# A change to a kernel

A Trainium2 kernel in raw Bass. Each change is traced through the code before it is run; then its result is given, and at the end why.

## The inputs

From the reference program:

~~~python
kernel_name = 'mk_decoder_preln_d1_seqx_r8_77fd4f'
~~~

The reference program's inputs, by name, type and shape:

~~~text
x: float32 [8, 128, 128]
ctx_1024: float32 [8, 128, 128]
mask_Bx1xSxS2_bk1: bool [8, 1, 128, 128]
L0_attn_Wq_w: float32 [128, 128]
L0_attn_Wq_b: float32 [128]
L0_attn_Wk_w: float32 [128, 128]
L0_attn_Wk_b: float32 [128]
L0_attn_Wv_w: float32 [128, 128]
L0_attn_Wv_b: float32 [128]
L0_attn_convq_w: float32 [128, 128, 3]
L0_attn_convq_b: float32 [128]
L0_attn_convk_w: float32 [128, 128, 3]
L0_attn_convk_b: float32 [128]
L0_attn_qproj_w: float32 [128, 256]
L0_attn_qproj_b: float32 [128]
L0_attn_kproj_w: float32 [128, 256]
L0_attn_kproj_b: float32 [128]
L0_attn_tau1_w: float32 [256, 1, 3]
L0_attn_tau1_b: float32 [256]
L0_attn_tau2_w: float32 [16, 256, 1]
L0_attn_tau2_b: float32 [16]
L0_attn_del1_w: float32 [256, 1, 3]
L0_attn_del1_b: float32 [256]
L0_attn_del2_w: float32 [16, 256, 1]
L0_attn_del2_b: float32 [16]
L0_attn_out_w: float32 [128, 128]
L0_attn_out_b: float32 [128]
L0_xattn_Wq: float32 [128, 128]
L0_xattn_bq: float32 [128]
L0_xattn_Wk: float32 [128, 128]
L0_xattn_bk: float32 [128]
L0_xattn_Wv: float32 [128, 128]
L0_xattn_bv: float32 [128]
L0_xattn_Wo: float32 [128, 128]
L0_xattn_bo: float32 [128]
L0_ffn_router_w: float32 [64, 128]
L0_ffn_e_bias: float32 [64]
L0_ffn_Wg: float32 [64, 128, 64]
L0_ffn_Wu: float32 [64, 128, 64]
L0_ffn_Wd: float32 [64, 64, 128]
L0_ffn_SWg: float32 [128, 128]
L0_ffn_SWu: float32 [128, 128]
L0_ffn_SWd: float32 [128, 128]
~~~

## The kernel

This version passes the check below. Parts that the changes do not touch are left out, as marked.

~~~python
from contextlib import ExitStack
import concourse.bass as bass
from concourse import mybir
F32 = mybir.dt.float32
F32R = mybir.dt.float32r
F16 = mybir.dt.float16
BF16 = mybir.dt.bfloat16
I32 = mybir.dt.int32
U8 = mybir.dt.uint8
ALU = mybir.AluOpType
ACT = mybir.ActivationFunctionType
AX = mybir.AxisListType
P = 128
B = 8
T = B * P
H, DK = 16, 8
G = 4
J = H // G
HALF = T // 2
E, I = 64, 64
PAIRS = E * I // P
# ... lines 22 to 25 left out
STEPS = 2 * B
S_HI, S_MID, S_LO = 2, 2 + DK, 2 + 2 * DK
PER_HALF = PAIRS + 1
UNITS = 2 * PER_HALF
LAG = 3
RING = 8
FIRST = 4
ROWS = 4
BODY = 8
# ... lines 35 to 48 left out
def decoder_layer(nc, x, ctxT, mask, pack_a, pack_b, w3, rowsd, outT):
    cols_a, n_a = columns(PACK_A)
    cols_b, n_b = columns(PACK_B)
    with ExitStack() as ctx:
# ... lines 53 to 56 left out
        bank = [ctx.enter_context(nc.psum_tensor(f"bank{i}", [P, 512], F32)) for i in range(8)]
# ... lines 58 to 64 left out
        ring = sb("ring", [P, RING, 3, P])
# ... lines 66 to 106 left out
        HB, HE = B // 2, B // 2 * E
        sc = flat_tau[:, 0:2 * HE].rearrange("p (b e) -> p b e", b=B)
        masked, replaced = (flat_tau[:, HE * i:HE * i + HE].rearrange("p (b e) -> p b e", b=HB) for i in (2, 3))
        gcmp = flat_q[:, 0:3 * HE].rearrange("p (i b g f) -> p i b g f", i=3, b=HB, g=GE)
        coef = flat_q[:, 3 * HE:4 * HE].rearrange("p (b e) -> p b e", b=HB)
        sfc = flat_k[:, 0:HE].rearrange("p (b g e) -> p b g e", b=HB, g=GE)
# ... lines 113 to 115 left out
        chl = halves[:, 2 * T:2 * T + HALF].rearrange("p (b a e) -> p b a e", b=HB, a=2)
# ... lines 117 to 123 left out
        whigu, wlogu = (parts[:, 8 * i:8 * i + 8, :].rearrange("p (k m) c -> p k m c", k=4) for i in range(2))
# ... lines 125 to 133 left out
        ld_w = [sem(f"ld_w{i}") for i in range(RING)]
# ... lines 135 to 176 left out
        (scored, maxed, max_split, max_turned, qbd_high, qbd_ready, scoredT, exped, pv_done, o_copied, o_turned, normed,
         on_turned, on_copied, projected, residual) = (sem(n) for n in (
             "scored", "maxed", "max_split", "max_turned", "qbd_high", "qbd_ready", "scoredT", "exped", "pv_done", "o_copied",
             "o_turned", "normed", "on_turned", "on_copied", "projected", "residual"))
        logits_done = sem("logits_done")
        scores_ready = sem("scores_ready")
# ... lines 183 to 190 left out
        xhi_ready = sem("xhi_ready")
        xlo_ready = sem("xlo_ready")
        x3T_ready = sem("x3T_ready")
        whigu_ready = sem("whigu_ready")
        wlogu_ready = sem("wlogu_ready")
# ... lines 196 to 216 left out
            def link(ins):
                ins.then_inc(step, 1)
                count[0] += 1
                eng.wait_ge(step, count[0])
            return link, count
        def normalise(eng, link, n, lo, hi, fused):
            v, y, a, vh = (nwt[:, i, lo:hi] for i in range(4))
            eng.wait_ge(stats_ready, B * n + hi)
            link(eng.tensor_scalar(v, mv[:, lo:hi, 1], EPS, None, ALU.add))
            link(eng.tensor_scalar(vh, v, -0.5, None, ALU.mult))
            link(eng.tensor_scalar(y.bitcast(I32), v.bitcast(I32), -0.5, RSQRT_MAGIC, ALU.mult, ALU.add))
            for _ in range(3):
                link(eng.tensor_tensor(a, vh, y, ALU.mult))
                link(eng.tensor_tensor(a, a, y, ALU.mult))
                if fused:
                    link(eng.scalar_tensor_tensor(out=y, in0=a, scalar=1.5, in1=y, op0=ALU.add, op1=ALU.mult))
                else:
                    link(eng.tensor_scalar(a, a, 1.5, None, ALU.add))
# ... lines 235 to 237 left out
            for b in range(lo, hi):
                eng.tensor_scalar(xn[:, b, :], xres[:, b, :], mv[:, b, 0:1], nwt[:, 1, b:b + 1],
                                  ALU.subtract, ALU.mult).then_inc(xn_ready, 1)
        def add_bias(eng, bias, lo, hi, done):
            eng.wait_ge(xn_ready, done)
            eng.tensor_tensor(xres[:, lo:hi, :], xres[:, lo:hi, :],
                              bias.unsqueeze(1).broadcast_to([P, hi - lo, P]), ALU.add).then_inc(bias_added, 1)
        def wait(eng, signal, value):
            if not isinstance(value, int) or value > 0:
# ... lines 247 to 253 left out
        def spread_in(it, k):
            before = k // ROWS - 1 - (1 if k > PER_HALF and k % ROWS == PER_HALF % ROWS else 0)
            return 16 * (BODY // ROWS) * it + (16 * before + 16)
        def over_units(eng, body, last, first=0):
            n = first
            for start, trips in LOOPS:
                if n <= start:
                    for k in range(n, start):
                        body(0, k)
                    with eng.Fori(0, trips) as it:
                        for k in range(start, start + BODY):
                            body(it, k)
                    n = start + BODY * trips
# ... lines 267 to 269 left out
        def _(sp):
# ... lines 271 to 276 left out
            for pair in range(RING):
                sp.dma_start(ring[:, pair, :, :], w3v[:, pair, :, :]).then_inc(ld_w[pair], 16)
            sp.wait_ge(rows_ready, 3)
            for s in range(1, STEPS):
# ... lines 281 to 286 left out
            def load(it, k):
                n, pair = BODY * it + k, BODY * it + k % PER_HALF
                if not isinstance(it, int) or n < UNITS:
                    sp.wait_ge(wlogu_ready, n + (1 - RING))
                    sp.wait_ge(wlod_ready, n + (1 - RING))
                    src = w3v[:, pair, :, :] if isinstance(it, int) else w3v[:, bass.ds(pair, 1), :, :]\
                        .rearrange("p o m c -> p (o m) c")
                    sp.dma_start(ring[:, k % RING, :, :], src).then_inc(ld_w[k % RING], 16)
                kc = k - ROWS
                c = kc // PER_HALF
                if kc == PER_HALF + 1:
                    rows_out(1)
                if kc != PER_HALF:
                    sp.wait_ge(h_done, BODY * it + (kc + 1 - ROWS))
                    e0 = 2 * BODY * it + (2 * (kc - PER_HALF * c) - 2)
                    src = rowsd[c, bass.ds(e0, 2), :] if not isinstance(it, int) else rowsd[c, e0:e0 + 2, :]
# ... lines 303 to 309 left out
            over_units(sp, load, UNITS + ROWS, RING)
# ... lines 311 to 315 left out
        def _(pe):
# ... lines 317 to 435 left out
            def scoresT(s, g):
# ... lines 437 to 441 left out
                wait(pe, exped, i - 1)
# ... lines 443 to 447 left out
            def pv(s, g):
                i = G * s + g
                pe.wait_ge(exped, i + 1)
# ... lines 451 to 456 left out
            def turn_out(s):
                pe.wait_ge(o_copied, s + 1)
                wait(pe, residual, s)
                for g in range(G):
                    last = pe.transpose(bank[6][:, P * g:P * g + P], oT[:, g, :], ident)
                last.then_inc(o_turned, 1)
# ... lines 463 to 466 left out
            def project(s):
                pe.wait_ge(on_copied, s + 1)
                mm(bank[6][:, P:2 * P], onT[:, :], A("woT") if s < B else Bw("wo")).then_inc(projected, 1)
# ... lines 470 to 482 left out
                stack(bank[7 - 2 * (g % 2)], 0, qhl, c, g, q_stacked)
            r0, r1 = cols_b["routerT"]
            def router_scores(c, out):
                pe.wait_ge(x3T_ready, c + 1)
                for b in range(4 * c, 4 * c + 4):
                    last = mm(out[:, E * (b % 4):E * (b % 4) + E], xnT[:, b, 1:1 + P], pb[:, r0:r1])
                last.then_inc(logits_done, 1)
            pe.wait_ge(kst_ready, G)
            pe.wait_ge(klo_ready, 3)
            pe.wait_ge(khi_ready, 3)
            scores(0, 0)
            scores(0, 1)
            pe.wait_ge(qst_ready, G)
            for c in range(2):
                values(0, c, bank[6 - 2 * c])
            scores(0, 2)
            scores(0, 3)
            for s in range(STEPS + 1):
                now, ahead = s < STEPS, s + 1 < STEPS
                inputs, making = {6: 0, 10: 1}.get(s), {7: 0, 11: 1}.get(s)
                early = ahead and making is None
                if early:
                    scores(s + 1, 0)
                if now:
                    turn_max(s)
                if early:
                    scores(s + 1, 1)
# ... lines 510 to 516 stand in the diff
                    pe.wait_ge(khi_ready, 4)
                    pe.wait_ge(delta_sum, 1)
                if s == 1:
                    pe.wait_ge(v_copied, 1)
                    pe.wait_ge(bank4_zeroed, 1)
                    pe.wait_ge(values_scaled, 1)
                if s == B - 2:
                    pe.wait_ge(mask_ready, 1)
                if s >= 1:
                    pv(s - 1, 0)
                    pv(s - 1, 1)
                    if early:
# ... lines 529 to 534 stand in the diff
                if now:
                    scoresT(s, 0)
# ... lines 537 to 544 stand in the diff
                    second_stack(making, 1)
                if now:
                    scoresT(s, 2)
                if making is not None:
                    scores(s + 1, 0)
                    second_stack(making, 2)
                    scores(s + 1, 1)
                if now:
# ... lines 553 to 559 stand in the diff
                    scores(s + 1, 3)
                later(s, 3)
                if inputs is not None:
# ... lines 563 to 570 stand in the diff
                pe.wait_ge(residual, B + b + 1)
                pe.matmul(bank[b // 4][:, P * (b % 4):P * (b % 4) + P], xres[:, b, :], ident,
                          start=(b % 4 == 0), stop=False, skip_group_check=True)
            def products(it, k):
                n, c, w, p = BODY * it + k, k // PER_HALF, k % 4, k % 2
                xh, xl = xhl[:, 0, HALF * c:HALF * c + HALF], xhl[:, 1, HALF * c:HALF * c + HALF]
                pe.wait_ge(wlogu_ready, n + 1)
                for m, (out, signal, used) in enumerate((
                        (bank[2 + p], gate_done, silu_done), (bank[4 + p], up_done, gu_done))):
                    wait(pe, used, n + (-1))
                    mm(out[:, :], whigu[:, w, m, :], xh, True, False)
                    mm(out[:, :], whigu[:, w, m, :], xl, False, False)
                    mm(out[:, :], wlogu[:, w, m, :], xh, False, True).then_inc(signal, 1)
            def turn_coefficients(c):
                pe.wait_ge(coef_ready, c + 1)
                for b in range(4):
                    last = pe.transpose(bank[1][0:E, P * b:P * b + P], coef[:, b, :], ident)
                last.then_inc(rowsT_done, 1)
            def turn_parts():
                pe.wait_ge(chl_ready, 1)
                for b in range(4):
                    last = pe.transpose(bank[1][:, :].bitcast(F16)[:, P * b:P * b + P],
                                        chl[:, b, :, :].rearrange("p a e -> p (a e)"), identh[:, :])
                last.then_inc(coefT_done, 1)
            pe.wait_ge(xhi_ready, 1)
            pe.wait_ge(xlo_ready, 1)
            pe.wait_ge(exped, G * STEPS)
            pe.wait_ge(o_copied, STEPS)
            products(0, 0)
            turn_on(STEPS - 1)
            products(0, 1)
            project(STEPS - 1)
            pe.wait_ge(maxed, G * STEPS)
            for b in range(4):
                accumulate_residual(b)
            def unit(it, k):
# ... lines 607 to 619 stand in the diff
                    pe.wait_ge(sel_ready, 1)
                    pe.wait_ge(residual, STEPS)
                    pe.wait_ge(scores_ready, 1)
                if peeled and n == 2:
                    turn_coefficients(0)
                if peeled and n == PER_HALF + 1:
                    pe.wait_ge(rowsT_copied, 2)
                    for b in range(4, B):
                        accumulate_residual(b)
                if peeled and 1 <= n < FIRST:
                    wait(pe, h_done, n - 1)
                    pe.matmul(bank[6 + p][:, :], sel[:, 2 * n - 2:2 * n, :].rearrange("p e i -> p (e i)"),
                              cT, start=True, stop=True).then_inc(coefb_done, 1)
                if not peeled or n >= LAG:
                    kd = k - LAG
                    w = kd % 4
                    pe.wait_ge(wlod_ready, BODY * it + (kd + 1))
                    pe.wait_ge(hlo_ready, BODY * it + (kd + 1))
                    acc, stop = bank[kd // PER_HALF][:, :], peeled and kd % PER_HALF == PER_HALF - 1
                    pe.matmul(acc, whid[:, w, :], hhi[:, w, :], start=False, stop=False, skip_group_check=True)
                    pe.matmul(acc, whid[:, w, :], hlo[:, w, :], start=False, stop=False, skip_group_check=True)
                    pe.matmul(acc, wlod[:, w, :], hhi[:, w, :], start=False, stop=stop,
                              skip_group_check=True).then_inc(down_done, 1)
                if peeled and n == 4:
                    pe.wait_ge(rowsT_copied, 1)
                    turn_inputs(2, 1, bank[1])
                if peeled and n == 6:
                    pe.wait_ge(xhi_ready, 2)
                    router_scores(1, bank[1])
            over_units(pe, unit, UNITS + LAG)
        @block.scalar
        def _(act):
# ... lines 652 to 662 left out
            def first_taps(n, w, bias):
                for r in range(2):
                    w0, b0 = cols_a[w][0] + 3 * r, cols_a[bias][0] + r
                    act.activation(conv[:, 2 * n + r, :, :], xnT[:, :, 0:P], ACT.Identity,
                                   bias=pa[:, b0:b0 + 1], scale=pa[:, w0:w0 + 1]).then_inc(conv_part, 1)
# ... lines 668 to 717 left out
            act.activation(edelta[:, :, :], edelta[:, :, :], ACT.Exp).then_inc(delta_ready, 1)
# ... lines 719 to 727 left out
            def exponential(s, g):
# ... lines 729 to 731 left out
                act.activation(probs[:, i % 8, :, :].rearrange("p j t -> p (j t)"), bank[2 + i % 2][:, :],
                               ACT.Exp, scale=SCALE).then_inc(exped, 1)
# ... lines 734 to 741 left out
            def expert_inputs(c, b):
                act.wait_ge(xT_done, 4 + c + 1)
                act.activation(half(xnT, c, 1), four(b), ACT.Copy).then_inc(x3T_ready, 1)
                act.activation(xhl[:, 0, HALF * c:HALF * c + HALF].rearrange("p (b t) -> p b t", b=4),
                               four(b), ACT.Copy).then_inc(xhi_ready, 1)
            def router_scores(c):
                act.wait_ge(logits_done, c + 1)
                act.activation(sc[:, 4 * c:4 * c + 4, :].rearrange("p b e -> p (b e)"), bank[7 - 6 * c][:, 0:HE],
                               ACT.Sigmoid).then_inc(scores_ready, 1)
            def high_gate_up(it, k):
                act.wait_ge(ld_w[k % RING], loaded(it, k))
                act.activation(whigu[:, k % 4, :, :], ring[:, k % RING, 0:2, :], ACT.Copy).then_inc(whigu_ready, 1)
            def high_down(it, k):
                act.wait_ge(ld_w[k % RING], loaded(it, k))
                act.activation(whid[:, k % 4, :], ring[:, k % RING, 2, :], ACT.Copy).then_inc(whid_ready, 1)
            def second_stacked(c, g):
                act.wait_ge(q_stacked, G * (2 + c) + g + 1)
                act.activation(half(qst[:, g, :, :], c), four(7), ACT.Copy).then_inc(qst_ready, 1)
            def later_stacked(what, n, c, g):
                if what == "q":
                    act.wait_ge(q_stacked, G * c + g + 1)
                    act.activation(half(qst[:, g, :, :], c), four(7), ACT.Copy).then_inc(qst_ready, 1)
                elif what == "k":
                    stacked_keys(n, c, g)
            def later(s, place):
                if (s, place) in PLACES:
                    later_stacked(*LATER[PLACES.index((s, place))])
            for s in range(STEPS + 1):
                inputs, making = {6: 0, 10: 1}.get(s), {7: 0, 11: 1}.get(s)
                if s < STEPS:
                    queries_with_max(s)
                later(s, 0)
                if making is not None:
# ... lines 775 to 780 stand in the diff
                if s < STEPS:
                    exponential(s, 0)
                    exponential(s, 1)
                later(s, 2)
                if making is not None:
                    second_stacked(making, 0)
                if s < STEPS:
                    exponential(s, 2)
                if making is not None:
                    second_stacked(making, 2)
                if s < STEPS:
                    exponential(s, 3)
                later(s, 3)
                if inputs is not None:
# ... lines 795 to 805 stand in the diff
                n, p = BODY * it + k, k % 2
                peeled = isinstance(it, int)
                act.wait_ge(gate_done, n + 1)
                wait(act, gu_done, n + (-1))
                act.activation(sg[:, 4 * p:4 * p + 4, :], four(2 + p), ACT.Silu).then_inc(silu_done, 1)
                if not peeled or 1 <= n < UNITS - 2:
                    wait(act, up_done, n + (-1))
                    high_gate_up(it, k + 2)
                wait(act, down_done, n + (-3))
# ... lines 815 to 824 stand in the diff
                if peeled and n == 4:
                    expert_inputs(1, 1)
                if peeled and n == 6:
                    router_scores(1)
                if peeled and n == UNITS - 1:
                    high_product(it, k)
            def high_product(it, k):
                act.wait_ge(h_done, BODY * it + (k + 1))
                wait(act, down_done, BODY * it + (k - 3))
                act.activation(hhi[:, k % 4, :].rearrange("p (b t) -> p b t", b=4), hx[k % 4],
                               ACT.Copy).then_inc(hhi_ready, 1)
            over_units(act, unit, UNITS)
            for c in range(2):
                act.wait_ge(down_done, PER_HALF * (c + 1))
                act.activation(outs[:, c, :], bank[c][:, :], ACT.Copy).then_inc(out_copied, 1)
        @block.vector
        def _(dve):
            link, steps = chain(dve, dve_step)
            def stats_of(b):
                link(dve.bn_stats(stats[:, b, :], xres[:, b, :]))
                dve.bn_aggr(mv[:, b, :], stats[:, b, :]).then_inc(stats_ready, 1)
            def half(t, c, shift=0):
                return t[:, 4 * c:4 * c + 4, shift:shift + P]
            def four(b):
                return bank[b][:, :].rearrange("p (b t) -> p b t", b=4)
            dve.wait_ge(ld_x, 16)
            for b in range(B):
                dve.bn_stats(stats[:, b, :], xres[:, b, :]).then_inc(dve_step, 1)
# ... lines 853 to 861 left out
            for n, (dst, proj) in enumerate(((foldq, "qp1T"), (foldk, "kp1T"))):
                dve.wait_ge(folded, n + 1)
                link(dve.tensor_copy(dst[:, :, :].rearrange("p k o -> p (k o)"), bank[2 + n][:, 0:3 * P]))
                dve.tensor_tensor(dst[:, 1, :], dst[:, 1, :], A(proj), ALU.add).then_inc(fold_copied, 1)
            for n, bias in enumerate(("qpb", "kpb")):
                dve.tensor_tensor(foldb[:, n:n + 1], bank[4][:, n:n + 1], A(bias), ALU.add).then_inc(fold_copied, 1)
            def later_taps(n, w):
                for r in range(2):
# ... lines 870 to 872 left out
                    link(dve.scalar_tensor_tensor(out=y, in0=xnT[:, :, 1:1 + P], scalar=pa[:, w0 + 1:w0 + 2],
                                                  in1=y, op0=ALU.mult, op1=ALU.add))
                    dve.scalar_tensor_tensor(out=y, in0=xnT[:, :, 2:2 + P], scalar=pa[:, w0 + 2:w0 + 3],
                                             in1=y, op0=ALU.mult, op1=ALU.add).then_inc(conv_done, 1)
# ... lines 877 to 888 left out
            def values(n, c, bias, b0):
                dve.wait_ge(v_done, 2 * n + c + 1)
                for b in range(4 * c, 4 * c + 4):
                    last = dve.tensor_tensor(
                        vs[n][:, b, :, 0:DK],
                        bank[b0][:, P * (b % 4):P * (b % 4) + P].rearrange("p (h d) -> p h d", h=H),
                        bias.rearrange("p (h d) -> p h d", h=H), ALU.add)
                last.then_inc(v_copied, 1)
            for c in range(2):
                dve.wait_ge(q_done, c + 1)
                dve.wait_ge(tau_ready, c + 1)
                dve.scalar_tensor_tensor(out=half(qc, c), in0=four(5 + c), scalar=foldb[:, 0:1], in1=half(tauT, c),
                                         op0=ALU.add, op1=ALU.mult).then_inc(q_ready, 1)
            def low_queries(n, c):
                dve.wait_ge(qhi_ready, 2 * n + c + 1)
                dve.tensor_tensor(half(qhl[:, 1, :, :], c), half(qc, c), half(qhl[:, 0, :, :], c).bitcast(F32),
                                  ALU.subtract).then_inc(qlo_ready, 1)
            def low_keys(n, c, b, bias):
                dve.wait_ge(khi_ready, 2 * n + c + 1)
                dve.scalar_tensor_tensor(out=half(khl[n][:, 1, :, :], c), in0=four(b), scalar=bias,
                                         in1=half(khl[n][:, 0, :, :], c).bitcast(F32), op0=ALU.add,
                                         op1=ALU.subtract).then_inc(klo_ready, 1)
# ... lines 911 to 931 left out
            def split_max(s):
# ... lines 933 to 936 left out
                dve.tensor_tensor(cols[:, :, :, 1:2], rawmax[:, s % 2, :, :].unsqueeze(3), cols[:, :, :, 0:1],
                                  ALU.subtract).then_inc(max_split, 1)
# ... lines 939 to 944 left out
                last.then_inc(qbd_ready, 1)
            def norm(s):
                dve.wait_ge(o_turned, s + 1)
                o = bank[6][:, :].rearrange("p (h c) -> p h c", h=H)
                link(dve.reciprocal(rec[:, :].unsqueeze(2), o[:, :, DK:DK + 1]))
                wait(dve, on_turned, s)
                dve.tensor_tensor(on[:, :, :], o[:, :, 0:DK], rec[:, :].unsqueeze(2).broadcast_to([P, H, DK]),
                                  ALU.mult).then_inc(normed, 1)
            def add_residual(s):
                b = s % B
                dve.wait_ge(projected, s + 1)
                dve.wait_ge(bias_added, 1 if s < B else 2 + b // 4)
                dve.tensor_tensor(xres[:, b, :], xres[:, b, :], bank[6][:, P:2 * P], ALU.add).then_inc(residual, 1)
                dve.wait_ge(residual, s + 1)
                stats_of(b)
            def low_gate_up(it, k):
                dve.wait_ge(whigu_ready, BODY * it + (k + 1))
                dve.tensor_tensor(wlogu[:, k % 4, :, :], ring[:, k % RING, 0:2, :], whigu[:, k % 4, :, :].bitcast(F32),
                                  ALU.subtract).then_inc(wlogu_ready, 1)
            NG = HB * GE
            taken = [HE]
            def scratch(n):
                taken[0] += n
                return flat_k[:, taken[0] - n:taken[0]]
            pairs = lambda w: scratch(NG * w).rearrange("p (n e) -> p n e", e=w)
            a4, b4 = pairs(4), pairs(4)
            rounds = [(w, [pairs(w) for _ in range(4)]) for w in (2, 1)]
            gs, rank, chosen, wsum = scratch(NG).rearrange("p (b g) -> p b g", g=GE), scratch(NG), scratch(NG), scratch(HB)
# ... lines 973 to 978 stand in the diff
            def first_round(c):
                link(dve.tensor_tensor(a4, s8[:, :, 0:4], s8[:, :, 4:8], ALU.max))
                link(dve.tensor_tensor(b4, s8[:, :, 0:4], s8[:, :, 4:8], ALU.min))
            def last_rounds(c):
                hi, lo = a4, b4
                for width, (nh, t1, t2, nl) in rounds:
                    link(dve.tensor_tensor(t1, hi[:, :, 0:width], hi[:, :, width:2 * width], ALU.min))
                    link(dve.tensor_tensor(t2, lo[:, :, 0:width], lo[:, :, width:2 * width], ALU.max))
                    link(dve.tensor_tensor(nh, hi[:, :, 0:width], hi[:, :, width:2 * width], ALU.max))
                    link(dve.tensor_tensor(nl, t1, t2, ALU.max))
                    hi, lo = nh, nl
                link(dve.tensor_tensor(gs, hi[:, :, 0].rearrange("p (b g) -> p b g", g=GE),
                                       lo[:, :, 0].rearrange("p (b g) -> p b g", g=GE), ALU.add))
            f2 = lambda i: gcmp[:, i, :, :, :].rearrange("p b g f -> p b (g f)")
            def compare_groups(c):
                other = gs.unsqueeze(2).broadcast_to([P, HB, GE, GE])
                own = gs.unsqueeze(3).broadcast_to([P, HB, GE, GE])
                link(dve.tensor_tensor(gcmp[:, 0, :, :, :], other, own, ALU.is_gt))
                link(dve.tensor_tensor(gcmp[:, 1, :, :, :], other, own, ALU.is_equal))
            def rank_groups(c):
                dve.wait_ge(ones_ready, 3 + GE)
                lowb = low[:, :, :].rearrange("p g f -> p (g f)").unsqueeze(1).broadcast_to([P, HB, GE * GE])
                link(dve.tensor_tensor(f2(2), f2(1), lowb, ALU.mult))
                link(dve.tensor_tensor(f2(0), f2(0), f2(2), ALU.add))
            def mask_groups(c):
                link(dve.tensor_reduce(rank, gcmp[:, 0, :, :, :].rearrange("p b g f -> p (b g) f"), AX.X, ALU.add))
                link(dve.tensor_scalar(chosen, rank, TOP_GROUPS - 0.5, None, ALU.is_lt))
                link(dve.tensor_tensor(masked[:, :, :].rearrange("p b (g e) -> p (b g) e", g=GE), s8,
                                       chosen.unsqueeze(2).broadcast_to([P, NG, E // GE]), ALU.mult))
            def pick_eight(c):
                for b in range(HB):
                    dve.max(top8[:, b, :], masked[:, b, :]).then_inc(dve_step, 1)
                steps[0] += HB
                dve.wait_ge(dve_step, steps[0])
                for b in range(HB):
                    dve.match_replace(replaced[:, b, :], top8[:, b, :], masked[:, b, :], -3e38).then_inc(dve_step, 1)
                steps[0] += HB
                dve.wait_ge(dve_step, steps[0])
            def keep_scores(c):
                wait(dve, rowsT_done, c)
                link(dve.tensor_tensor(coef[:, :, :], replaced[:, :, :], masked[:, :, :], ALU.not_equal))
                link(dve.tensor_tensor(coef[:, :, :], coef[:, :, :], sc[:, half_of(c), :], ALU.mult))
            def sum_scores(c):
                link(dve.tensor_reduce(wsum, coef[:, :, :], AX.X, ALU.add))
                link(dve.tensor_scalar(wsum, wsum, 1e-20, None, ALU.add))
                link(dve.reciprocal(wsum, wsum))
                link(dve.tensor_scalar(wsum, wsum, ROUTE_SCALE, None, ALU.mult))
            def coefficients(c):
                dve.tensor_tensor(coef[:, :, :], coef[:, :, :], wsum.unsqueeze(2).broadcast_to([P, HB, E]),
                                  ALU.mult).then_inc(coef_ready, 1)
                dve.wait_ge(coef_ready, c + 1)
                if c == 0:
                    link(dve.tensor_copy(chl[:, :, 0, :], coef[:, :, :]))
                    dve.tensor_tensor(chl[:, :, 1, :], coef[:, :, :], chl[:, :, 0, :], ALU.subtract)\
                        .then_inc(chl_ready, 1)
# ... lines 1034 to 1039 left out
            dve.tensor_tensor(edelta[:, :, :], bank[3][:, 0:B * H].rearrange("p (b h) -> p b h", b=B),
                              A("del2b").unsqueeze(1).broadcast_to([P, B, H]), ALU.add).then_inc(delta_sum, 1)
# ... lines 1042 to 1047 left out
            dve.wait_ge(v_copied, 2)
            dve.memset(bank[4][:, :], 0.0).then_inc(bank4_zeroed, 1)
            for s in range(STEPS + 1):
                ahead = s + 1 < STEPS
                early = ahead and s not in (7, 11)
                if s < STEPS:
                    split_max(s)
                if early:
                    maximum(s + 1, 0)
                if s < STEPS:
                    queries_with_max(s)
                if early:
                    maximum(s + 1, 1)
                if s in (2, 3):
                    values(1, s - 2, Bw("bv"), 7)
                if ahead and not early:
                    c = 0 if s == 7 else 1
                    dve.wait_ge(qhi_ready, 3 + c)
                    dve.scalar_tensor_tensor(out=half(qhl[:, 1, :, :], c), in0=four(7), scalar=Bw("bq"),
                                             in1=half(qhl[:, 0, :, :], c).bitcast(F32), op0=ALU.add,
                                             op1=ALU.subtract).then_inc(qlo_ready, 1)
                if s >= 2:
                    add_residual(s - 2)
                if early:
                    maximum(s + 1, 2)
                    maximum(s + 1, 3)
                elif ahead:
                    second_stacked(c, 1)
# ... lines 1076 to 1111 stand in the diff
                    dve.tensor_copy(hx[k % 4], gu[:, 4 * p:4 * p + 4, :]).then_inc(h_done, 1)
                else:
                    if peeled and n < FIRST:
                        dve.wait_ge(coefb_done, n)
                        factor = four(6 + p)
                    else:
# ... lines 1118 to 1123 stand in the diff
                unit(0, k)
                if k in SECOND_ROUTER:
                    SECOND_ROUTER[k](1)
            over_units(dve, unit, UNITS, PER_HALF - 1)
        @block.gpsimd
        def _(pool):
            for t in (xnT, qin, kin):
                pool.memset(t[:, :, 0:1], 0.0).then_inc(pads_ready, 1)
                pool.memset(t[:, :, P + 1:P + 2], 0.0).then_inc(pads_ready, 1)
            pool.memset(kbd[:, :, :, :, :].bitcast(F32), 0.0).then_inc(rows_ready, 1)
            pool.memset(pick[:, :, :, :].bitcast(F32), 0.0).then_inc(rows_ready, 1)
            for v in vs:
                pool.memset(v[:, :, :, DK:DK + 1], 1.0).then_inc(ones_ready, 1)
            pool.memset(negmax[:, :, :], 0.0).then_inc(ones_ready, 1)
            pool.memset(qbd[:, :, :, :, :].bitcast(F32), 0.0).then_inc(rows_ready, 1)
            pool.memset(low[:, :, :], 0.0).then_inc(ones_ready, 1)
            pool.wait_ge(ones_ready, 4)
            for g in range(1, GE):
                pool.memset(low[:, g, 0:g], 1.0).then_inc(ones_ready, 1)
            pool.wait_ge(ld_a, 16)
            add_bias(pool, A("bo"), 0, B, B)
            pool.wait_ge(ld_mask, 16)
            pool.tensor_scalar(maskb[:, :, :], masku[:, :, :], MASKED, None, ALU.mult).then_inc(mask_ready, 1)
            link, steps = chain(pool, pool_step)
            pool.wait_ge(delta_ready, 2)
            pool.wait_ge(v_copied, 2)
            v0 = vs[0][:, :, :, :].rearrange("p b h d -> p (b h) d")
            pool.tensor_tensor(v0, v0, edelta[:, :, :].rearrange("p b h -> p (b h)").unsqueeze(2)
                               .broadcast_to([P, B * H, DK + 1]), ALU.mult).then_inc(values_scaled, 1)
            pool.wait_ge(exped, G)
            pool.wait_ge(qbd_ready, 1)
            pool.wait_ge(bias_added, 1)
            link(pool.tensor_tensor(i2[:, :], ident[:, 0:E], ident[:, E:2 * E], ALU.add))
            pool.tensor_copy(sel[:, :, :], i2[:, 0:SPREAD].unsqueeze(2).broadcast_to([P, SPREAD, I])).then_inc(sel_ready, 1)
            pool.wait_ge(ld_b, 16)
            for c in range(2):
                normalise(pool, link, 1, 4 * c, 4 * c + 4, False)
                add_bias(pool, Bw("bo"), 4 * c, 4 * c + 4, B + 4 * c + 4)
            def low_inputs(c):
                pool.wait_ge(xhi_ready, c + 1)
                pool.wait_ge(x3T_ready, c + 1)
                pool.tensor_tensor(xhl[:, 1, HALF * c:HALF * c + HALF].rearrange("p (b t) -> p b t", b=4),
# ... lines 1166 to 1171 stand in the diff
            def unit(it, k):
                n = BODY * it + k
                pool.wait_ge(whid_ready, n + 1)
                pool.tensor_tensor(wlod[:, k % 4, :], ring[:, k % RING, 2, :], whid[:, k % 4, :].bitcast(F32),
                                   ALU.subtract).then_inc(wlod_ready, 1)
                pool.wait_ge(hhi_ready, n + 1)
                pool.tensor_tensor(hlo[:, k % 4, :].rearrange("p (b t) -> p b t", b=4), hx[k % 4],
                                   hhi[:, k % 4, :].bitcast(F32).rearrange("p (b t) -> p b t", b=4),
                                   ALU.subtract).then_inc(hlo_ready, 1)
                if isinstance(it, int) and n == 5:
                    low_inputs(1)
            over_units(pool, unit, UNITS)
def kernel(**inputs):
    import numpy as np
    import concourse.bacc as bacc
    from concourse.bass_utils import run_bass_kernel_spmd
    a = {k: np.asarray(v) for k, v in inputs.items()}
    att = lambda n: a["L0_attn_" + n]
    xat = lambda n: a["L0_xattn_" + n]
    ffn = lambda n: a["L0_ffn_" + n]
    col = lambda v: v.reshape(P, 1)
    row = lambda v: np.broadcast_to(v.reshape(1, -1), (P, v.size))
    taps = lambda w: w.transpose(0, 2, 1).reshape(P, 3 * P)
    second = lambda w: w.reshape(H, P, 2).transpose(1, 2, 0).reshape(P, 2 * H)
    part_a = dict(
        ident=np.eye(P, dtype=np.float32),
        ones_rows=col(np.float32(np.arange(P) % 32 < 2)), wqT=att("Wq_w").T, wkT=att("Wk_w").T, wvT=att("Wv_w").T,
        cq=taps(att("convq_w")), ck=taps(att("convk_w")),
# ... lines 1200 to 1229 left out
~~~

## The check

Each version is built for the chip and then run in the instruction-level simulator with its race detector on. The run must end, and the outputs must be finite and agree with the reference within bounds. A version can fail by a data race, a semaphore race, a deadlock, NaN or inf, wrong values, a read of memory that it has not written, or a refusal by the build. The simulator fills memory that was never written with NaN and refuses most reads of bytes that still belong to an earlier tile. The race detector takes semaphore waits and drains, with what follows from them, as order. Queue order serves between TensorE's matmuls and transposes, except in the row-tile case below; on another engine it does not order a compute instruction's write after an earlier compute instruction's read, whatever the distance. It also counts as data races, when nothing orders them, two engines on one PSUM bank and 32-partition quadrant, reads included; two matmuls from different row tiles of one tiling mode into one bank and quadrant; and two Pool instructions in which different Q7 cores both read or both write the same 16 partitions, the cores being counted from each operand's start partition. A wait on an engine's compute instruction covers its earlier compute instructions. Most reads of SBUF or PSUM bytes last written under another tensor's name are refused, padding included.

## Change 1, to the kernel above

~~~diff
--- before.py
+++ after.py
@@ -510,7 +510,10 @@
                 later(s, 0)
                 if making is not None:
                     second_queries(making)
-                if s >= 2:
+                if s == STEPS - 1:
+                    pe.wait_ge(xhi_ready, 1)
+                    router_scores(0, bank[7])
+                if s >= 2 and now:
                     project(s - 2)
                 if s == 0:
                     pe.wait_ge(klo_ready, 4)
@@ -529,6 +532,8 @@
                         scores(s + 1, 2)
                     pv(s - 1, 2)
                     pv(s - 1, 3)
+                    if not now:
+                        project(s - 2)
                 elif early:
                     scores(s + 1, 2)
                 later(s, 1)
@@ -537,8 +542,8 @@
                     scoresT(s, 1)
                 if early:
                     scores(s + 1, 3)
-                    if s >= 1:
-                        turn_out(s - 1)
+                if s >= 1 and making is None:
+                    turn_out(s - 1)
                 later(s, 2)
                 if making is not None:
                     second_stack(making, 0)
@@ -553,7 +558,7 @@
                     scoresT(s, 3)
                 if making is not None:
                     second_stack(making, 3)
-                if s >= 1 and not early:
+                if making is not None:
                     turn_out(s - 1)
                 if making is not None:
                     scores(s + 1, 2)
@@ -563,8 +568,6 @@
                     second_inputs(inputs)
                 if s == STEPS - 2:
                     turn_inputs(2, 0, bank[7])
-                if s == STEPS - 1:
-                    router_scores(0, bank[7])
                 if 1 <= s < STEPS:
                     turn_on(s - 1)
             def accumulate_residual(b):
@@ -607,13 +610,14 @@
                 n, p = BODY * it + k, k % 2
                 peeled = isinstance(it, int)
                 if peeled and n == 1:
+                    products(0, 2)
                     turn_parts()
                 if peeled and n == PER_HALF - 1:
                     pe.wait_ge(scores_ready, 2)
                     turn_coefficients(1)
                 if peeled and n == PER_HALF:
                     pe.wait_ge(xlo_ready, 2)
-                if not peeled or 2 <= n < UNITS:
+                if not peeled or LAG <= n < UNITS:
                     products(it, k)
                 if peeled and n == 1:
                     pe.wait_ge(coefT_ready, 1)
@@ -775,6 +779,10 @@
                     act.wait_ge(q_done, 3 + making)
                     act.activation(half(qhl[:, 0, :, :], making), four(7), ACT.Identity, bias=Bw("bq"))\
                         .then_inc(qhi_ready, 1)
+                if s == STEPS - 1:
+                    act.wait_ge(logits_done, 1)
+                    act.activation(sc[:, 0:HB, :], bank[7][:, 0:HE].rearrange("p (b e) -> p b e", b=HB), ACT.Exp,
+                                   scale=-1.0).then_inc(scores_ready, 1)
                 if s >= 1:
                     copy_o(s - 1)
                 later(s, 1)
@@ -795,11 +803,6 @@
                     copy_inputs(1, inputs, 7)
                 if s == STEPS - 2:
                     expert_inputs(0, 7)
-                if s == STEPS - 1:
-                    router_scores(0)
-                    high_gate_up(0, 0)
-                    high_gate_up(0, 1)
-                    high_gate_up(0, 2)
                 if s >= 1:
                     copy_on(s - 1)
             def unit(it, k):
@@ -815,10 +818,10 @@
                 high_down(it, k)
                 if not peeled or n > 0:
                     high_product(it, k - 1)
-                if peeled and n == 0:
+                if peeled and n == 1:
                     act.wait_ge(coefT_done, 1)
                     act.activation(cT, bank[1][:, :].bitcast(F16)[:, 0:HALF], ACT.Copy).then_inc(coefT_ready, 1)
-                if peeled and n in (1, PER_HALF - 1):
+                if peeled and n in (2, PER_HALF - 1):
                     c = n // (PER_HALF - 1)
                     act.wait_ge(rowsT_done, c + 1)
                     act.activation(coef_rows[:, c, :], bank[1][0:E, :], ACT.Copy).then_inc(rowsT_copied, 1)
@@ -973,6 +976,9 @@
             half_of = lambda c: slice(HB * c, HB * c + HB)
             def score_with_bias(c):
                 dve.wait_ge(scores_ready, c + 1)
+                if c == 0:
+                    link(dve.tensor_scalar(sc[:, 0:HB, :], sc[:, 0:HB, :], 1.0, None, ALU.add))
+                    link(dve.reciprocal(sc[:, 0:HB, :], sc[:, 0:HB, :]))
                 link(dve.tensor_tensor(sfc[:, :, :, :].rearrange("p b g e -> p b (g e)"), sc[:, half_of(c), :],
                                        Bw("e_bias").unsqueeze(1).broadcast_to([P, HB, E]), ALU.add))
             s8 = sfc[:, :, :, :].rearrange("p b g e -> p (b g) e")
@@ -1076,36 +1082,36 @@
                     maximum(s + 1, 0)
                     maximum(s + 1, 1)
                     second_stacked(c, 3)
+                if s == STEPS - 1:
+                    score_with_bias(0)
                 if s == STEPS:
-                    score_with_bias(0)
+                    compare_groups(0)
+                if s >= 1:
+                    norm(s - 1)
+                if s == STEPS - 1:
                     first_round(0)
                     last_rounds(0)
-                if s >= 1:
-                    norm(s - 1)
                 if ahead and not early:
                     maximum(s + 1, 2)
                     maximum(s + 1, 3)
-                if s == STEPS - 1:
-                    low_gate_up(0, 0)
-                    low_gate_up(0, 1)
-                    low_gate_up(0, 2)
-            compare_groups(0)
             rank_groups(0)
             mask_groups(0)
             add_residual(STEPS - 1)
             pick_eight(0)
             keep_scores(0)
-            sum_scores(0)
-            coefficients(0)
-            def unit(it, k):
+            def gate_times_up(it, k):
                 n, p = BODY * it + k, k % 2
-                peeled = isinstance(it, int)
                 dve.wait_ge(silu_done, n + 1)
                 dve.wait_ge(up_done, n + 1)
                 dve.tensor_tensor(gu[:, 4 * p:4 * p + 4, :], sg[:, 4 * p:4 * p + 4, :], four(4 + p), ALU.mult)\
                     .then_inc(gu_done, 1)
-                if not peeled or 1 <= n < UNITS - 2:
+                if not isinstance(it, int) or 1 <= n < UNITS - 2:
                     low_gate_up(it, k + 2)
+            def unit(it, k):
+                n, p = BODY * it + k, k % 2
+                peeled = isinstance(it, int)
+                if not peeled or n != 1:
+                    gate_times_up(it, k)
                 dve.wait_ge(gu_done, n + 1)
                 wait(dve, hlo_ready, n + (-3))
                 if peeled and n % PER_HALF == 0:
@@ -1118,6 +1124,10 @@
                         dve.wait_ge(ld_c[k % ROWS], spread_in(it, k))
                         factor = spread[:, k % ROWS, :, :]
                     dve.tensor_tensor(hx[k % 4], gu[:, 4 * p:4 * p + 4, :], factor, ALU.mult).then_inc(h_done, 1)
+                if peeled and n == 0:
+                    gate_times_up(0, 1)
+                    sum_scores(0)
+                    coefficients(0)
             SECOND_ROUTER = {8: score_with_bias, 10: first_round, 12: last_rounds, 14: compare_groups, 16: rank_groups,
                              18: mask_groups, 20: pick_eight, 22: keep_scores, 24: sum_scores, 26: coefficients}
             for k in range(PER_HALF - 1):
@@ -1166,6 +1176,13 @@
                                    xnT[:, 4 * c:4 * c + 4, 1:1 + P],
                                    xhl[:, 0, HALF * c:HALF * c + HALF].bitcast(F32).rearrange("p (b t) -> p b t", b=4),
                                    ALU.subtract).then_inc(xlo_ready, 1)
+            pool.wait_ge(exped, G * B)
+            for k in range(LAG):
+                pool.wait_ge(ld_w[k], 16)
+                pool.tensor_copy(whigu[:, k, :, :], ring[:, k, 0:2, :]).then_inc(whigu_ready, 1)
+                pool.wait_ge(whigu_ready, k + 1)
+                pool.tensor_tensor(wlogu[:, k, :, :], ring[:, k, 0:2, :], whigu[:, k, :, :].bitcast(F32),
+                                   ALU.subtract).then_inc(wlogu_ready, 1)
             normalise(pool, link, 2, 0, 4, False)
             low_inputs(0)
             normalise(pool, link, 2, 4, B, False)
~~~

### Trace

**Step 1. Hunks in order.**
- PE, top of step: `router_scores(0, bank[7])` moves to s=15 after `turn_max`, with `xhi_ready` 1. `project(s-2)` gains `and now`.
- PE, after `pv`: `project(14)` now issues at s=16 behind `pv(15,3)`; bank 6.
- PE: `turn_out` at s=15 and 16 moves ahead of `later(s,2)`; bank 6.
- PE: the late `turn_out` remains for `making` only; the late `router_scores` goes.
- PE `unit`: `products(0,2)` moves to n=1; the range starts at LAG=3.
- ACT: at s=15 an Exp with scale -1 from bank 7 into `sc`; Sigmoid of half 0 and `high_gate_up` 0..2 go.
- ACT `unit`: cT copy moves to n=1, row copy to n=2.
- DVE: `+1` and reciprocal on `sc`; router pieces start at s=15; `low_gate_up` 0..2 go; `gate_times_up(0,1)`, `sum_scores`, `coefficients` follow unit 0.
- Pool: after `exped` 32, makes `whigu`/`wlogu` 0..2.

**Step 2. Router on PE at s=15: does bank 7 still hold anything?** `turn_inputs(2, 0, bank[7])` is issued at s=14. ACT reads bank 7 twice in `expert_inputs(0,7)`, the second read incrementing `xhi_ready`. The new `pe.wait_ge(xhi_ready, 1)` orders both reads before the write. `x3T_ready` 1 gives `xnT`. The other s=15 PE work cannot be on bank 7 unguarded, because the passing code issued all of it between `turn_inputs` and the old router, while ACT was free to be reading. The next printed writer is the coefficient matmul at n=1, into `bank[6 + p]` = bank 7, after `pe.wait_ge(scores_ready, 1)`, which the Exp read increments. Bank 7 closes there.

**Step 3. ACT Exp and the s=15 cycle.** ACT waits `logits_done` 1 before `copy_o(14)`. PE reaches the router after `turn_max(15)`, which needs the maximum of step 15 and DVE `split_max(15)`, the first DVE work of s=15. The router does not need `copy_o(14)`. PE then runs `project(13)`, pv(14), scoresT(15,0), scoresT(15,1), `turn_out(14)`. The printed wait of scoresT(15,1) is `exped` 60, complete at s=14. `turn_out(14)` needs `o_copied` 15 (ACT, right after Exp) and `residual` 14 (DVE `add_residual(13)`, placed before `score_with_bias(0)`). DVE then waits `scores_ready` 1, then norm(14) waits `o_turned` 15. No cycle. scoresT(15,2) needs `exped` 61, and ACT reaches exponential(15,0) after `copy_o(14)`.

**Step 4. The end of the steps.** At s=16, `project(14)` waits `on_copied` 15, from `copy_on(14)` at the end of ACT's s=15, fed by `turn_on(14)`. pv(15) needs `exped` 64, unrelated. `turn_out(15)` waits `residual` 15: DVE's `add_residual(14)` comes before `compare_groups(0)` and norm(15), and needs `projected` 15. PE issues `project(14)` before `turn_out(15)`, so this is met. On bank 6, `project(14)` writes after norm(14)'s read through normed, `turn_on`, `copy_on`.

**Step 5. Arithmetic of the router.** `exp(-x)`, plus 1, reciprocal is the sigmoid. `sc[:, 0:HB, :]` is [P,4,64] and bank 7 columns 0:256 rearrange to the same. Both in-place DVE operations are linked. `score_with_bias(1)` skips them, as half 1 keeps Sigmoid. Do `flat_tau`, `flat_k`, `flat_q` still have readers in s=15? Their other views lie in omitted lines. The printed tau use ends with the first queries, and second-attention queries go from bank 7 directly to `qhl`. No printed line reads the three in s=15.

**Step 6. Pool's three slots.** `tensor_copy` ring to `whigu[:, k]`, shape [P,2,P] on both sides, in SBUF. `ld_w[k]` 16 is the first load. The subtraction waits `whigu_ready` k+1. Does `parts` still hold live attention data after `exped` 32? Its other views are omitted. The wait covers every scoresT of the first attention and PE work queued before it, so it fits data of that attention. This cannot be settled from printed lines.

**Step 7. Two engines on `whigu_ready` and `wlogu_ready`.** Could ACT's increment for k=3 satisfy Pool's wait for 3? ACT issues it in unit n=1 after `gate_done` 2. PE issues `products(0,0)` only after `pe.wait_ge(xlo_ready, 1)`. Pool increments `xlo_ready` in `low_inputs(0)`, after all three slots and after its wait for `whigu_ready` 3. So Pool's six increments come before any ACT or DVE increment. DVE's `wlogu_ready` 4 waits `whigu_ready` 4. Both counts have one order. SP's reload of slot 0 waits `wlogu_ready` 1 and `wlod_ready` 1, after the Pool reads.

**Step 8. Units 0 to 3, waits by hand.**
- PE: `products(0,0)`, `turn_on(15)`, `products(0,1)`, `project(15)`. DVE `add_residual(15)` takes `projected` 16, then pick and keep.
- DVE unit 0: `silu_done` 1, `up_done` 1, gu 1, h 1. Then `gate_times_up(0,1)`: `silu_done` 2 from ACT n=1, gu 2, `low_gate_up(0,3)` with `whigu_ready` 4. ACT issues that conversion before its wait on `coefT_done`. Then `coefficients(0)` gives `chl_ready` 1.
- PE n=1: `products(0,2)` waits `silu_done` 1, `gu_done` 1, `wlogu_ready` 3; then `turn_parts`. ACT n=1 passes `high_product(0,0)` on h 1, then copies cT. PE waits `coefT_ready` 1, then `coefb_done` 1.
- DVE unit 1 skips the repeated product, waits gu 2 and `coefb_done` 1, gives h 2.
- ACT n=2: `gate_done` 3, gu 1, `high_product(0,1)` on h 2, then `rowsT_done` 1. PE n=2 `turn_coefficients(0)` needs `coef_ready` 1, already given.
- PE n=3: `products(0,3)` waits silu 2, gu 2, `wlogu_ready` 4.

The chain drains. `c = n // (PER_HALF - 1)` gives 2//32=0 and 32//32=1.

**Step 9. Write after read in the reordered units.** gu slot 0 is read by h(0) and rewritten by `gate_times_up(0,2)`. DVE waits `silu_done` 3, and that Silu follows ACT's wait on h 1 in n=1; ordered. sg slot 0 is rewritten after `wait(act, gu_done, 1)`. Banks 2 and 4 for k=2 wait `silu_done` 1 and `gu_done` 1. Bank 1: `turn_coefficients(0)` follows `coefT_ready` 1, and `turn_inputs(2,1)` follows `rowsT_copied` 1. `whigu` slot 0 for k=4 waits `up_done` 1; `wlogu` slot 0 follows `up_done` 3.

**Step 10. Remaining aliases.** ACT now can write hhi(0) while `chl` is live; where `chl`'s tensor `halves` is shared is left out. GPSIMD touches only SBUF in the new loop, which suits the Trainium skill's PSUM page rule that this engine has no PSUM access.

**Step 11. Weighing.** No printed line gives a race or a cycle. The riskiest new access is Pool's early write of `whigu`/`wlogu` into `parts`, guarded by `pool.wait_ge(exped, G * B)`; its handover to ACT and DVE is closed by `pe.wait_ge(xlo_ready, 1)`. The residual doubt is the unseen layout of `parts` and the flat tensors. The forecast is a pass.

Verdict before the run: it passes the check (chance of passing: 77 in 100).

### Result

The version passed the check.

## Why change 1 passed

A near version failed with a data race:

~~~text
PsumBankConflict: PSUM bank conflict (core 0): PE WRITE(bank7) and the earlier Activation READ(bank7) both use PSUM bank 7, partitions 0-31, and nothing orders them: the earlier instruction is Activation instruction #174 and engine PE is only synchronized with Activation instructions through #173.
Prior Instruction I-2829 : ACT Activation out=[dt.float32r@khl1_set:[[2048, 128], [1, 512]]] in=[dt.float32@bank7_set:[[512, 128], [1, 512]], 0, 1, 0] func=ActivationFunctionType.Copy  update:S[xhi_ready]++1
[cut]
~~~

From that version to this one:

~~~diff
--- before.py
+++ after.py
@@ -512,4 +512,5 @@
                     second_queries(making)
                 if s == STEPS - 1:
+                    pe.wait_ge(xhi_ready, 1)
                     router_scores(0, bank[7])
                 if s >= 2 and now:
~~~

The easiest place to break was bank 7 at s = 15. `turn_inputs(2, 0, bank[7])` fills it at s = 14. ACT's `expert_inputs(0, 7)` then reads it twice: first the copy that increments `x3T_ready`, then the copy that increments `xhi_ready`. `router_scores(0, bank[7])` itself waits only for `x3T_ready`, which orders just the first read.

In the kernel before the change, the router came at the end of s = 15, after `project(13)`. That waits for `on_copied` 14, likely raised by `copy_on(13)`, which ACT issues after `expert_inputs(0, 7)`. Change 1 moves the router ahead of `project(13)` and loses that cover. The added `pe.wait_ge(xhi_ready, 1)` restores it.

The near version lacks only that line. Its message names the pair: a PE write of bank 7 against ACT instruction #174, whose update is `xhi_ready`, with PE synchronized only through #173, likely the `x3T_ready` copy.

The deciding rule, that two engines on one PSUM bank and quadrant need an order, reads included, is in the check above; the message reports a case of it. The Trainium skill's PSUM page likewise says such overlap raises a collision on trn2. How this version behaves on a chip: not run.

The trace in hindsight. Step 2 decided it: it names both ACT reads and closes the second with the `xhi_ready` wait. One supporting claim there is false: the passing code issued the other s = 15 work "while ACT was free to be reading". There `project(13)` waited for `on_copied` 14 early in s = 15, after the reads, so only `turn_max(15)` and `later(15, 0)` came before that cover within s = 15. The step thus missed what had protected the old router. Nor was all of that work issued before the old router: `turn_on(14)` came after it.

Steps 5, 6 and 10 rested on left-out layouts of the flat tensors, `parts` and `halves`. The pass settles those aliasing doubts for the simulator. The semaphore counts of steps 3, 4, 7, 8 and 9 hold on recount.

To carry over. When PE work on a PSUM bank is moved earlier, list every other engine's accesses to that bank, reads and writes, and check that waits before the new place cover the last of each engine; a wait that the move jumps over may have been the only cover.
